# First normalisation phase of the GIN layer: node-block loads, statistics and completion counts reworked to half-block granularity

A Trainium2 kernel in raw Bass, reviewed for correctness before it was run.

## The reference

~~~python
import numpy as np
import jax
import jax.numpy as jnp
def _softmax(x, axis=-1):
    return jax.nn.softmax(x, axis=axis)
def _gelu(x):
    return jax.nn.gelu(x, approximate=True)
def _silu(x):
    return jax.nn.silu(x)
def _sigmoid(x):
    return jax.nn.sigmoid(x)
def _layernorm(x, axis=-1, eps=1e-05):
    m = jnp.mean(x, axis=axis, keepdims=True)
    v = jnp.var(x, axis=axis, keepdims=True)
    return (x - m) / jnp.sqrt(v + eps)
def _scatter_add(tgt, idx, src, axis=0):
    return tgt.at[idx].add(src)
def _segment_sum(src, seg, n):
    return jax.ops.segment_sum(src, seg, n)
kernel_name = 'mk_gnn_preln_d2_gnn_r64_d3a5fb'
def setup_inputs(seed: int=0):
    np.random.seed(seed)
    _w = jnp.asarray
    def _rec_inputs():
        import jax
        import jax.numpy as jnp
        _gk = jax.random.key(seed)
        x = -0.000202 + 1 * jax.random.normal(jax.random.fold_in(_gk, 1), (100000, 128), jnp.float32)
        src = jax.random.randint(jax.random.fold_in(_gk, 2), (25000,), 0, 100000, jnp.int32)
        dst = jnp.minimum((100000 * jax.random.uniform(jax.random.fold_in(_gk, 3), (25000,)) ** 2.0).astype(jnp.int32), 99999)
        _o = jnp.argsort(dst, stable=True)
        src = src[_o]
        dst = dst[_o]
        edge_attr_32 = 0.000196303 + 1.00016 * jax.random.normal(jax.random.fold_in(_gk, 11), (25000, 32), jnp.float32)
        return (x, src, dst, edge_attr_32)
    x, src, dst, edge_attr_32 = _rec_inputs()
    def _L0_gnn_setup():
        import jax, jax.numpy as jnp
        import numpy as np
        N_NODES = 50000
        N_EDGES = 12500
        D = 128
        EDGE_DIM = 32
        BN_EPS = 1e-05
        def _batchnorm(x, gamma, beta):
            mean = jnp.mean(x, axis=0)
            var = jnp.var(x, axis=0)
            return (x - mean) * jax.lax.rsqrt(var + BN_EPS) * gamma + beta
        key = jax.random.key(seed)
        ks = jax.random.split(key, 8)
        s_e = 1.0 / np.sqrt(EDGE_DIM)
        s_d = 1.0 / np.sqrt(D)
        return {'x': jax.random.normal(ks[0], (N_NODES, D), dtype=jnp.float32), 'edge_index': jax.random.randint(ks[1], (2, N_EDGES), 0, N_NODES, dtype=jnp.int32), 'edge_attr': jax.random.normal(ks[2], (N_EDGES, EDGE_DIM), dtype=jnp.float32), 'epsilon': jnp.zeros((1,), dtype=jnp.float32), 'We': jax.random.uniform(ks[3], (EDGE_DIM, D), jnp.float32, -s_e, s_e), 'be': jnp.zeros((D,), jnp.float32), 'W1': jax.random.uniform(ks[4], (D, D), jnp.float32, -s_d, s_d), 'b1': jnp.zeros((D,), jnp.float32), 'g1': jnp.ones((D,), jnp.float32), 'beta1': jnp.zeros((D,), jnp.float32), 'W2': jax.random.uniform(ks[5], (D, D), jnp.float32, -s_d, s_d), 'b2': jnp.zeros((D,), jnp.float32), 'g2': jnp.ones((D,), jnp.float32), 'beta2': jnp.zeros((D,), jnp.float32)}
    _L0_gnn_all = _L0_gnn_setup()
    _L0_gnn_in = {k: v for k, v in _L0_gnn_all.items() if k in ('epsilon', 'We', 'be', 'W1', 'b1', 'g1', 'beta1', 'W2', 'b2', 'g2', 'beta2')}
    del _L0_gnn_all
    def _L1_gnn_setup():
        import jax, jax.numpy as jnp
        import numpy as np
        N_NODES = 50000
        N_EDGES = 9375
        IN_CH = 128
        OUT_CH = 128
        key = jax.random.key(seed)
        k1, k2, k3, k4 = jax.random.split(key, 4)
        x = jax.random.normal(k1, (N_NODES, IN_CH), dtype=jnp.float32)
        edge_index = jax.random.randint(k2, (2, N_EDGES), 0, N_NODES, dtype=jnp.int64)
        W = jax.random.normal(k3, (OUT_CH, IN_CH), dtype=jnp.float32) * (1.0 / np.sqrt(IN_CH))
        b = jax.random.normal(k4, (OUT_CH,), dtype=jnp.float32) * 0.01
        return {'x': x, 'edge_index': edge_index, 'W': W, 'b': b}
    _L1_gnn_all = _L1_gnn_setup()
    _L1_gnn_in = {k: v for k, v in _L1_gnn_all.items() if k in ('W', 'b')}
    del _L1_gnn_all
    return {'x': x, 'src': src, 'dst': dst, 'edge_attr_32': edge_attr_32, 'L0_gnn_epsilon': _L0_gnn_in['epsilon'], 'L0_gnn_We': _L0_gnn_in['We'], 'L0_gnn_be': _L0_gnn_in['be'], 'L0_gnn_W1': _L0_gnn_in['W1'], 'L0_gnn_b1': _L0_gnn_in['b1'], 'L0_gnn_g1': _L0_gnn_in['g1'], 'L0_gnn_beta1': _L0_gnn_in['beta1'], 'L0_gnn_W2': _L0_gnn_in['W2'], 'L0_gnn_b2': _L0_gnn_in['b2'], 'L0_gnn_g2': _L0_gnn_in['g2'], 'L0_gnn_beta2': _L0_gnn_in['beta2'], 'L1_gnn_W': _L1_gnn_in['W'], 'L1_gnn_b': _L1_gnn_in['b']}
def reference(x, src, dst, edge_attr_32, L0_gnn_epsilon, L0_gnn_We, L0_gnn_be, L0_gnn_W1, L0_gnn_b1, L0_gnn_g1, L0_gnn_beta1, L0_gnn_W2, L0_gnn_b2, L0_gnn_g2, L0_gnn_beta2, L1_gnn_W, L1_gnn_b):
    import jax
    import jax.numpy as jnp
    def _L0_gnn_ref(x, edge_index, edge_attr, epsilon, We, be, W1, b1, g1, beta1, W2, b2, g2, beta2):
        import jax, jax.numpy as jnp
        import numpy as np
        N_NODES = 50000
        N_EDGES = 12500
        D = 128
        EDGE_DIM = 32
        BN_EPS = 1e-05
        def _batchnorm(x, gamma, beta):
            mean = jnp.mean(x, axis=0)
            var = jnp.var(x, axis=0)
            return (x - mean) * jax.lax.rsqrt(var + BN_EPS) * gamma + beta
        src, dst = (edge_index[0], edge_index[1])
        edge_feat = jax.nn.relu(edge_attr @ We + be)
        messages = x[src] + edge_feat
        agg = jax.ops.segment_sum(messages, dst, num_segments=x.shape[0])
        h = (1.0 + epsilon) * x + agg
        h = jax.nn.relu(_batchnorm(h @ W1 + b1, g1, beta1))
        h = jax.nn.relu(_batchnorm(h @ W2 + b2, g2, beta2))
        return h
    def _L1_gnn_ref(x, edge_index, W, b):
        import jax, jax.numpy as jnp
        import numpy as np
        N_NODES = 50000
        N_EDGES = 9375
        IN_CH = 128
        OUT_CH = 128
        row, col = (edge_index[0], edge_index[1])
        n = x.shape[0]
        deg = jax.ops.segment_sum(jnp.ones_like(row, dtype=x.dtype), row, num_segments=n)
        deg_inv_sqrt = jnp.where(deg > 0, jax.lax.rsqrt(jnp.where(deg > 0, deg, 1.0)), 0.0)
        norm = deg_inv_sqrt[row] * deg_inv_sqrt[col]
        msgs = norm[:, None] * x[col]
        agg = jax.ops.segment_sum(msgs, row, num_segments=n)
        return agg @ W.T + b
    edge_index = jnp.stack([src, dst])
    h = jnp.maximum(_layernorm(x, axis=-1), 0.0)
    x = x + _L0_gnn_ref(h, edge_index, edge_attr_32, L0_gnn_epsilon, L0_gnn_We, L0_gnn_be, L0_gnn_W1, L0_gnn_b1, L0_gnn_g1, L0_gnn_beta1, L0_gnn_W2, L0_gnn_b2, L0_gnn_g2, L0_gnn_beta2)
    h = jnp.maximum(_layernorm(x, axis=-1), 0.0)
    x = x + _L1_gnn_ref(h, edge_index, L1_gnn_W, L1_gnn_b)
    return x
_drawn_inputs = setup_inputs
def setup_inputs(seed=0):
    import zlib
    import numpy as np
    out = dict(_drawn_inputs(seed))
    spreads = {'L0_gnn_be': (0.0, 0.1),
     'L0_gnn_b1': (0.0, 0.8),
     'L0_gnn_g1': (1.0, 0.2),
     'L0_gnn_beta1': (0.0, 0.1),
     'L0_gnn_b2': (0.0, 0.8),
     'L0_gnn_g2': (1.0, 0.2),
     'L0_gnn_beta2': (0.0, 0.1)}
    factors = {'L1_gnn_b': 6.874}
    for name, (base, spread) in spreads.items():
        noise = np.random.default_rng([zlib.crc32(name.encode()), seed]).standard_normal(out[name].shape)
        drawn = base * np.exp(spread * noise) if base else spread * noise
        out[name] = jnp.asarray(drawn.astype(out[name].dtype))
    for name, factor in factors.items():
        out[name] = (out[name] * factor).astype(out[name].dtype)
    return out
~~~

## The kernel before

This version passed the check below.

Parts that the change does not touch are left out, as marked.

~~~python
import concourse.bass as bass
from concourse import mybir
from contextlib import ExitStack
def preln_gin_then_gcn(nc, x, src, dst, edge_attr, epsilon, We, be, W1, b1, g1, beta1,
                       W2, b2, g2, beta2, Wl, bl, out):
    f32, f16, i32 = mybir.dt.float32, mybir.dt.float16, mybir.dt.int32
    ALU = mybir.AluOpType
    ACT = mybir.ActivationFunctionType
    N, D = x.shape
    E, DE = edge_attr.shape
    P = 128
    J = 4
    GE = P * J
    NG = 2 * -(-E // (2 * GE))
    NTILE = NG * J
    G1, G2 = 5, 8
    GFULL = E // GE
    TFULL = E // P
    TREST = E - TFULL * P
    C = 8
    BN = P * C
    NB = -(-N // BN)
    TAIL = N - BN
    SEEN = ((NB - 1) * BN - TAIL) // C
    CN = 2 * C
    NBIG = -(-N // (P * CN))
    SEEN_BIG = (NBIG * P * CN - N) // CN
    BANK = 512
    PAD = N + G2 * P
    ROWS = out.shape[0]
    EPS = 1e-5
    QB = 9
    QW = 1 << QB
    HALVES = -(-(PAD + 1) // (QW * P))
    B = 6
    KEPT = (2, 5)
    SPILT = [u for u in range(B) if u not in KEPT]
    NKEPT = NB // B * len(KEPT)
    CUT = 34
    LAG = 4
    R = 3
    assert NB % B == 2 and NG == NBIG + 1 and (NBIG * P * CN - N) % CN == 0
    assert ROWS > PAD and (ROWS - N) % P == 0 and NG - 2 == GFULL and TREST > 0 and G1 <= G2
    assert ((NB - 1) * BN - TAIL) % C == 0 and TFULL // J == GFULL
    table = nc.dram_tensor("gin_input", (ROWS, D), f32, kind="Internal").ap()
    dis_tab = nc.dram_tensor("inv_sqrt_degree", (HALVES * P * QW, 1), f32, kind="Internal").ap()
    y1_s = nc.dram_tensor("y1_feature_major", (NB, P, BN), f32, kind="Internal").ap()
    def wait(eng, sem, value):
        if not (isinstance(value, int) and value <= 0):
            eng.wait_ge(sem, value)
    def steps(eng, n, ring, step, last, turns=1):
        full = (n - last) // ring
        for k in range(turns * ring):
            step(k // ring, k % ring)
        with eng.Fori(turns, full) as i:
            for u in range(ring):
                step(i, u)
        for k in range(full * ring, n):
            step(k // ring, k % ring)
    def moved(i, u, by, ring):
        return i + (u + by) // ring, (u + by) % ring
    def inside(k, n):
        return not isinstance(k, int) or 0 <= k < n
    def tail(k):
        return isinstance(k, int) and k == NB - 1
    def node_rows(t, k, lo=0):
        base = TAIL if tail(k) else BN * k
        return t[bass.ds(base + lo * C, (P - lo) * C), :].rearrange("(p c) d -> p (c d)", c=C)
    def kept(t, k):
        return t[:, bass.ds(k, 1), :].rearrange("p a f -> p (a f)")
    def spilled(t, k):
        return t[bass.ds(k, 1), :, :].rearrange("a p f -> p (a f)")
    def flat(t):
        return t[:, :, :].rearrange("p a f -> p (a f)")
    ctx = ExitStack()
    with ctx:
        def sem(name):
            return ctx.enter_context(nc.semaphore(name))
        def sems(name, n):
            return [sem(f"{name}{m}") for m in range(n)]
        def spilt_sems(name):
            return {u: sem(f"{name}{u}") for u in SPILT}
        def sb(name, shape, dt=f32, scope=ctx):
            return scope.enter_context(nc.sbuf_tensor(name, shape, dt))
        def ring(name, n, shape, dt=f32, scope=ctx):
            return [sb(f"{name}{m}", shape, dt, scope) for m in range(n)]
        ident = sb("ident", [P, P])
        earlier = sb("earlier", [P, P])
        trash = sb("trash", [P, G2])
        src_i = sb("src_i", [P, NG, J], i32)
        dst_i = sb("dst_i", [P, NG, J], i32)
        src_k = sb("src_k", [P, NG, J])
        dst_k = sb("dst_k", [P, NG, J])
        norm = ring("norm", 2, [P, NG, J])
        w1 = sb("w1", [D, D])
        w2 = sb("w2", [D, D])
        wlT = sb("wlT", [D, D])
        blB = sb("blB", [P, D])
        gain = sb("gain", [P, CN + J])
        sign = sb("sign", [P, 2])
        lneps = sb("lneps", [P, 1])
        cols = sb("cols", [P, 7])
        bn_s = sb("bn_s", [P, 2])
        bn_t = sb("bn_t", [P, 2])
        stat = sb("stat", [P, 2 * (NB - 1) + C, 6])
        big = sb("big", [P, max(NG * J * D + 3 * HALVES * QW, NKEPT * BN)])
        spare = big[:, NG * J * D:]
        msgs = big[:, 0:NG * J * D].rearrange("p (g f) -> p g f", g=NG)
        ykept = big[:, 0:NKEPT * BN].rearrange("p (n f) -> p n f", n=NKEPT)
        psum = [ctx.enter_context(nc.psum_tensor(f"psum{n}", [P, 2 * BANK], f32)) for n in range(4)]
        pool_go = sem("pool_go"); dve_go = sem("dve_go")
        with ExitStack() as edge_scope:
            WeB = sb("WeB", [P, J * D], f32, edge_scope)
            beB = sb("beB", [1, J * D], f32, edge_scope)
            ones = sb("ones", [1, P], f32, edge_scope)
            RN = 4
            EARLY_BIG = 2
            wide = CN * D
            assert spare.shape[1] >= 3 * wide
            xb = [t.rearrange("p (c d) -> p c d", c=CN) for t in
                  [t[:, :] for t in ring("n_x", RN - 1, [P, wide], f32, edge_scope)] + [spare[:, 2 * wide:3 * wide]]]
            n_xin = sems("n_xin", RN)
            def big_rows(t, k, lo=0):
                base = N - P * CN if isinstance(k, int) and k == NBIG - 1 else P * CN * k
                return t[bass.ds(base + lo * CN, (P - lo) * CN), :].rearrange("(p c) d -> p (c d)", c=CN)
            def load_big(sp, i, u):
                sp.dma_start(xb[u].rearrange("p c d -> p (c d)"), big_rows(x, RN * i + u)).then_inc(n_xin[u], 16)
            params = sem("params"); indices = sem("indices"); cleared = sem("cleared"); const = sem("const")
            rows_f = sem("rows_f"); turned = sem("turned"); keys = sem("keys"); placed = sem("placed"); sized = sem("sized"); emptied = sem("emptied"); wl_turned = sem("wl_turned")
            N_PARAMS = 2 * J + 4 + 1 + 7
            TA = min(P, NTILE); TB = NTILE - TA
            with ExitStack() as scope:
                wl = sb("wl", [D, D], f32, scope)
                w1_raw = sb("w1_raw", [D, D], f32, scope)
                epst = sb("epst", [P, 1], f32, scope)
                eps1 = sb("eps1", [P, 2], f32, scope)
                unit = sb("unit", [P, CN], f32, scope)
                trash_i = sb("trash_i", [P, G2], i32, scope)
                zeros = sb("zeros", [P, (ROWS - N) // P * D], f32, scope)
                idx_i = [ring(f"idx_i{n}", 2, [P, P], i32, scope) for n in range(2)]
                idx_f = [ring(f"idx_f{n}", 2, [P, P], f32, scope) for n in range(2)]
                with nc.Block() as block:
                    @block.sync
                    def _(sp):
                        sp.wait_ge(cleared, 3)
                        for n, edges in enumerate((src, dst)):
                            a, b = idx_i[n]
                            sp.dma_start(a[:, :], edges[0:TA * P].rearrange("(t e) -> t e", e=P)).then_inc(indices, 16)
                            sp.dma_start(b[0:TFULL - TA, :], edges[TA * P:TFULL * P].rearrange("(t e) -> t e", e=P)).then_inc(indices, 16)
                            sp.dma_start(b[TFULL - TA:TFULL - TA + 1, 0:TREST],
                                         edges[TFULL * P:E].rearrange("(t e) -> t e", t=1)).then_inc(indices, 16)
                        for j in range(J):
                            sp.dma_start(WeB[DE * j:DE * (j + 1), D * j:D * (j + 1)], We[:, :]).then_inc(params, 16)
                            sp.dma_start(beB[0:1, D * j:D * (j + 1)], be.rearrange("(a d) -> a d", a=1)).then_inc(params, 16)
                        sp.wait_ge(const, 9)
                        for t in (table, out):
                            sp.dma_start(t[N:ROWS, :].rearrange("(p r) d -> p (r d)", p=P), zeros[:, :]).then_inc(emptied, 16)
                        for u in range(EARLY_BIG):
                            load_big(sp, 0, u)
                        sp.wait_ge(params, 16 * N_PARAMS)
                        sp.wait_ge(emptied, 32)
                    @block.scalar
                    def _(act):
                        act.dma_start(epst[:, :], epsilon.rearrange("(a d) -> a d", a=1).broadcast_to((P, 1))).then_inc(params, 16)
                        for w, t in ((W1, w1_raw), (W2, w2), (Wl, wl)):
                            act.dma_start(t[:, :], w[:, :]).then_inc(params, 16)
                        act.dma_start(blB[:, :], bl.rearrange("(a d) -> a d", a=1).broadcast_to((P, D))).then_inc(params, 16)
                        for n, v in enumerate((b1, g1, beta1, b2, g2, beta2, bl)):
                            act.dma_start(cols[:, n:n + 1], v.rearrange("(p a) -> p a", a=1)).then_inc(params, 16)
                    @block.gpsimd
                    def _(pool):
                        pool.memset(idx_i[0][1][:, :], 0).then_inc(cleared, 1)
                        pool.memset(idx_i[1][1][:, :], 0).then_inc(cleared, 1)
                        pool.memset(WeB[:, :], 0.0).then_inc(cleared, 1)
                        pool.memset(ident[:, :], 0.0).then_inc(const, 1)
                        pool.memset(earlier[:, :], 1.0).then_inc(const, 1)
                        pool.memset(ones[:, :], 1.0).then_inc(const, 1)
                        pool.memset(zeros[:, :], 0.0).then_inc(const, 1)
                        pool.memset(lneps[:, :], EPS).then_inc(const, 1)
                        pool.iota(trash_i[:, :], pattern=[[P, G2]], base=N, channel_multiplier=1).then_inc(const, 1)
                        pool.wait_ge(const, 6)
                        pool.affine_select(out=ident[:, :], in_=ident[:, :], compare_op=ALU.not_equal, fill=1.0,
                                           base=0, pattern=[[-1, P]], channel_multiplier=1).then_inc(const, 1)
                        pool.affine_select(out=earlier[:, :], in_=earlier[:, :], compare_op=ALU.is_gt,
                                           fill=0.0, base=0, pattern=[[-1, P]], channel_multiplier=1).then_inc(const, 1)
                        pool.tensor_copy(trash[:, :], trash_i[:, :]).then_inc(const, 1)
                        pool.wait_ge(turned, 2)
                        for t in (src_k, dst_k):
                            pool.affine_select(out=t[:, GFULL:NG, :], in_=t[:, GFULL:NG, :], compare_op=ALU.is_gt,
                                               fill=float(PAD), base=E - GFULL * GE,
                                               pattern=[[-GE, NG - GFULL], [-P, J]], channel_multiplier=-1).then_inc(keys, 1)
                    @block.vector
                    def _(dve):
                        dve.wait_ge(indices, 16 * 6)
                        for n in range(2):
                            for h in range(2):
                                dve.tensor_copy(idx_f[n][h][:, :], idx_i[n][h][:, :]).then_inc(rows_f, 1)
                        dve.wait_ge(keys, 4)
                        for n, (k, i) in enumerate(((src_k, src_i), (dst_k, dst_i))):
                            dve.tensor_copy(flat(i), psum[n][:, 0:NTILE]).then_inc(placed, 1)
                            dve.tensor_copy(flat(k), psum[n][:, 0:NTILE]).then_inc(turned, 1)
                        dve.wait_ge(params, 16 * N_PARAMS)
                        dve.memset(unit[:, :], 1.0).then_inc(sized, 1)
                        dve.memset(sign[:, 1:2], 1.0).then_inc(sized, 1)
                        dve.memset(gain[:, CN:CN + J], 1.0).then_inc(sized, 1)
                        dve.tensor_scalar(eps1[:, 0:1], epst[:, :], 1.0, None, ALU.add).then_inc(sized, 1)
                        dve.wait_ge(sized, 4)
                        dve.tensor_scalar(eps1[:, 1:2], eps1[:, 0:1], 0.0, None, ALU.is_lt).then_inc(sized, 1)
                        dve.wait_ge(sized, 5)
                        dve.tensor_scalar(sign[:, 0:1], eps1[:, 1:2], -2.0, 1.0, ALU.mult, ALU.add).then_inc(sized, 1)
                        dve.wait_ge(sized, 6)
                        dve.tensor_scalar(gain[:, 0:CN], unit[:, :], eps1[:, 0:1], sign[:, 0:1], ALU.mult, ALU.mult).then_inc(sized, 1)
                        dve.tensor_scalar(w1[:, :], w1_raw[:, :], sign[:, 0:1], None, ALU.mult).then_inc(sized, 1)
                        dve.wait_ge(wl_turned, 1)
                        dve.tensor_copy(wlT[:, :], psum[2][:, 0:D]).then_inc(placed, 1)
                    @block.tensor
                    def _(pe):
                        pe.wait_ge(const, 9)
                        pe.wait_ge(rows_f, 4)
                        for n in range(2):
                            for h, t in enumerate((TA, TB)):
                                nc.tensor.transpose(psum[n][:, h * P:h * P + t], idx_f[n][h][0:t, :], ident[0:t, 0:t]).then_inc(keys, 1)
                        pe.wait_ge(params, 16 * N_PARAMS)
                        nc.tensor.transpose(psum[2][:, 0:D], wl[:, :], ident[:, :]).then_inc(wl_turned, 1)
            COLS = CN + J
            n_st = sem("n_st"); n_ch = sem("n_ch"); n_ap = sem("n_ap"); n_mn = sem("n_mn"); n_mv = sem("n_mv"); n_sd = sem("n_sd"); n_iv = sem("n_iv")
            n_rs = sem("n_rs"); n_nm = sem("n_nm"); n_h = sem("n_h"); n_out = sems("n_out", RN)
            g_ea = sems("g_ea", RN); g_gi = sem("g_gi"); g_xs = sems("g_xs", RN); g_h = sem("g_h"); g_msg = sem("g_msg")
            g_tp = sem("g_tp"); g_tc = sem("g_tc"); g_ef = sem("g_ef"); g_er = sem("g_er")
            with ExitStack() as scope:
                hb = [spare[:, v * wide:(v + 1) * wide].rearrange("p (c d) -> p c d", c=CN) for v in range(2)]
                st = ring("n_st_", RN, [P, COLS, 6], f32, scope)
                means = ring("n_means", RN, [P, COLS], f32, scope); apart = sb("n_apart", [P, COLS], f32, scope)
                within = sb("n_within", [P, COLS], f32, scope); between = sb("n_between", [P, COLS], f32, scope)
                var = ring("n_var", RN, [P, COLS], f32, scope); sd = ring("n_sd_", RN, [P, COLS], f32, scope)
                iv = ring("n_iv_", RN, [P, COLS], f32, scope)
                rs = ring("n_rs_", RN, [P, COLS], f32, scope); nm = ring("n_nm_", RN, [P, COLS], f32, scope)
                gi = ring("g_i", RN, [P, J], i32, scope); xs = ring("g_x", RN, [P, J, D], f32, scope); hs = sb("g_hs", [P, J, D], f32, scope)
                ea = ring("g_ea_", RN, [P, J, DE], f32, scope); eaT = ring("g_eaT", RN, [J * DE, P], f32, scope)
                ef = ring("g_ef_", 2, [P, J, D], f32, scope)
                eaT_p = [psum[v][:, 0:P] for v in range(RN)]
                ef_p = [psum[v][:, BANK:2 * BANK] for v in range(RN)]
                def has_block(k):
                    return inside(k, NBIG)
                def statistics_before(k):
                    return COLS * k
                def from_col(k):
                    return 0 if has_block(k) else CN
                with nc.Block() as block:
                    @block.sync
                    def _(sp):
                        def load(i, u):
                            k = RN * i + u
                            if has_block(k) and not (isinstance(k, int) and k < EARLY_BIG):
                                wait(sp, n_h, k - RN + 1)
                                if isinstance(k, int) and k == EARLY_BIG:
                                    sp.wait_ge(g_xs[0], 16 * J)
                                load_big(sp, i, u)
                            edge_features(i, u)
                            if inside(k - RN, NBIG):
                                store(i - 1, u)
                        def edge_features(i, u):
                            g = RN * i + u
                            if isinstance(g, int) and g > GFULL:
                                return
                            wait(sp, g_tp, g - RN + 1)
                            last = isinstance(g, int) and g == GFULL
                            n = TFULL - GFULL * J if last else J
                            sp.dma_start(ea[u][:, 0:n, :], edge_attr[bass.ds(GE * g, n * P), :].rearrange(
                                "(j p) d -> p j d", p=P)).then_inc(g_ea[u], 16)
                            if last:
                                sp.dma_start(ea[u][0:TREST, n, :], edge_attr[TFULL * P:E, :]).then_inc(g_ea[u], 16)
                        def store(i, u):
                            k = RN * i + u
                            wait(sp, n_h, k + 1)
                            lo = SEEN_BIG if isinstance(k, int) and k == NBIG - 1 else 0
                            sp.dma_start(big_rows(table, k, lo), hb[u % 2][lo:P].rearrange("p c d -> p (c d)")).then_inc(n_out[u], 16)
                        steps(sp, NG, RN, load, RN)
                        for k in range(NG - RN, NBIG):
                            store(k // RN, k % RN)
                        for u in range(RN):
                            sp.wait_ge(n_out[u], 16 * ((NBIG - u + RN - 1) // RN))
                    @block.gpsimd
                    def _(pool):
                        def gather(i, u):
                            g = RN * i + u
                            wait(pool, g_h, g - RN + 1)
                            pool.sem_inc(pool_go, 1)
                            pool.tensor_copy(gi[u][:, :], kept(src_i, g)).then_inc(g_gi, 1)
                            wait(pool, g_gi, g + 1)
                            pool.sem_inc(pool_go, 1)
                            for j in range(J):
                                pool.indirect_dma_start(
                                    out=xs[u][:, j, :], out_offset=None, in_=x[:, :],
                                    in_offset=bass.IndirectOffsetOnAxis(ap=gi[u][:, j:j + 1], axis=0)).then_inc(g_xs[u], 16)
                        steps(pool, NG, RN, gather, 2)
                    @block.vector
                    def _(dve):
                        def stats(i, u):
                            k = RN * i + u
                            wait(dve, n_nm, k - RN + 1)
                            if has_block(k):
                                wait(dve, n_xin[u], 16 * (i + 1))
                                for c in range(CN):
                                    dve.bn_stats(st[u][:, c, :], xb[u][:, c, :]).then_inc(n_st, 1)
                            wait(dve, g_xs[u], 16 * J * (i + 1))
                            for j in range(J):
                                dve.bn_stats(st[u][:, CN + j, :], xs[u][:, j, :]).then_inc(n_st, 1)
                        def chains(new, old):
                            if new:
                                k, u = RN * new[0] + new[1], new[1]
                                lo = from_col(k)
                                even, odd = st[u][:, lo:COLS, 0:3], st[u][:, lo:COLS, 3:6]
                                wait(dve, n_st, statistics_before(k) + COLS - lo)
                                dve.tensor_tensor(apart[:, lo:COLS], even[:, :, 1], odd[:, :, 1], ALU.subtract).then_inc(n_ap, 1)
                            if old:
                                m, v = RN * old[0] + old[1], old[1]
                                at = from_col(m)
                                wait(dve, n_sd, m + 1)
                                dve.reciprocal(iv[v][:, at:COLS], sd[v][:, at:COLS]).then_inc(n_iv, 1)
                            if new:
                                wait(dve, n_ap, k + 1)
                                dve.scalar_tensor_tensor(out=between[:, lo:COLS], in0=apart[:, lo:COLS], scalar=D / 4, in1=apart[:, lo:COLS],
                                                         op0=ALU.mult, op1=ALU.mult).then_inc(n_ch, 1)
                                dve.tensor_tensor(within[:, lo:COLS], even[:, :, 2], odd[:, :, 2], ALU.add).then_inc(n_ch, 1)
                            if old:
                                wait(dve, n_iv, m + 1)
                                dve.tensor_tensor(rs[v][:, at:COLS], gain[:, at:COLS], iv[v][:, at:COLS], ALU.mult).then_inc(n_rs, 1)
                            if new:
                                dve.tensor_tensor(means[u][:, lo:COLS], even[:, :, 1], odd[:, :, 1], ALU.add).then_inc(n_mn, 1)
                                wait(dve, n_ch, 2 * (k + 1))
                                dve.tensor_tensor(var[u][:, lo:COLS], between[:, lo:COLS], within[:, lo:COLS], ALU.add).then_inc(n_mv, 1)
                            if old:
                                wait(dve, n_rs, m + 1)
                                wait(dve, n_mn, m + 1)
                                dve.scalar_tensor_tensor(out=nm[v][:, at:COLS], in0=means[v][:, at:COLS], scalar=-0.5, in1=rs[v][:, at:COLS],
                                                         op0=ALU.mult, op1=ALU.mult).then_inc(n_nm, 1)
                        def messages(i, u):
                            g = RN * i + u
                            wait(dve, n_nm, g + 1)
                            wait(dve, g_msg, g)
                            for j in range(J):
                                m = dve.tensor_scalar(hs[:, j, :], xs[u][:, j, :], rs[u][:, CN + j:CN + j + 1], nm[u][:, CN + j:CN + j + 1],
                                                      ALU.mult, ALU.add)
                            m.then_inc(g_h, 1)
                            wait(dve, g_h, g + 1)
                            wait(dve, g_er, g + 1)
                            dve.scalar_tensor_tensor(out=kept(msgs, g), in0=flat(hs), scalar=0.0, in1=flat(ef[u % 2]),
                                                     op0=ALU.max, op1=ALU.add).then_inc(g_msg, 1)
                        def step(i, u):
                            k = RN * i + u
                            if inside(k + 2, NG):
                                stats(*moved(i, u, 2, RN))
                            chains(moved(i, u, 2, RN) if inside(k + 2, NG) else None,
                                   moved(i, u, 1, RN) if inside(k + 1, NG) else None)
                            messages(i, u)
                        stats(0, 0)
                        chains((0, 0), None)
                        chains(None, (0, 0))
                        stats(0, 1)
                        chains((0, 1), None)
                        steps(dve, NG, RN, step, RN)
                    @block.scalar
                    def _(act):
                        def root(i, u):
                            k = RN * i + u
                            lo = from_col(k)
                            wait(act, n_mv, k + 1)
                            act.activation(sd[u][:, lo:COLS], var[u][:, lo:COLS], ACT.Sqrt, bias=lneps[:, 0:1], scale=1.0 / D).then_inc(n_sd, 1)
                        def apply(i, u):
                            k = RN * i + u
                            wait(act, n_nm, k + 1)
                            if inside(k - 2, NG):
                                before = moved(i, u, -2, RN)
                                wait(act, n_out[before[1]], 16 * (before[0] + 1))
                            for c in range(CN):
                                a = act.activation(hb[u % 2][:, c, :], xb[u][:, c, :], ACT.Relu, bias=nm[u][:, c:c + 1],
                                                   scale=rs[u][:, c:c + 1])
                            a.then_inc(n_h, 1)
                        def turn(i, u):
                            wait(act, g_tp, RN * i + u + 1)
                            act.activation(eaT[u][:, :], eaT_p[u], ACT.Copy).then_inc(g_tc, 1)
                        def features(i, u):
                            g = RN * i + u
                            wait(act, g_ef, g + 1)
                            wait(act, g_msg, g - 1)
                            act.activation(flat(ef[u % 2]), ef_p[u], ACT.Relu).then_inc(g_er, 1)
                        def step(i, u):
                            k = RN * i + u
                            if has_block(k):
                                apply(i, u)
                            if inside(k + 1, NG):
                                features(*moved(i, u, 1, RN))
                            if inside(k + 2, NG):
                                turn(*moved(i, u, 2, RN))
                                root(*moved(i, u, 2, RN))
                        turn(0, 0)
                        turn(0, 1)
                        root(0, 0)
                        root(0, 1)
                        features(0, 0)
                        steps(act, NG, RN, step, RN)
                    @block.tensor
                    def _(pe):
                        def features(i, u):
                            g = RN * i + u
                            if not (isinstance(g, int) and g > GFULL):
                                extra = 16 if isinstance(g, int) and g == GFULL else 0
                                wait(pe, g_ea[u], 16 * (i + 1) + extra)
                            wait(pe, g_tc, g - RN + 1)
                            nc.tensor.transpose(eaT_p[u], flat(ea[u]), ident[:, :]).then_inc(g_tp, 1)
                            wait(pe, g_er, g - RN + 1)
                            nc.tensor.matmul(ef_p[u], ones[0:1, :], beB[0:1, :], start=True, stop=False)
                            wait(pe, g_tc, g + 1)
                            nc.tensor.matmul(ef_p[u], eaT[u][:, :], WeB[:, :], start=False, stop=True).then_inc(g_ef, 1)
                        steps(pe, NG, RN, features, 2)
        class Adding:
            def __init__(self, scope, name, target, ends, keys_f, layer, G, same, kT, tot_p):
                self.target, self.ends, self.keys_f, self.layer, self.G = target, ends, keys_f, layer, G
                self.same, self.kT, self.tot_p = same, kT, tot_p
                self.groups = NTILE // G
                self.last = E // (P * G)
                assert self.groups * G == NTILE and self.last == self.groups - 1
                self.kin = sems(name + "_kin", 2); self.compared = sem(name + "_compared"); self.cnt = sem(name + "_cnt"); self.dg = sem(name + "_dg")
                self.gp = sem(name + "_gp"); self.all = sem(name + "_all"); self.hp = sem(name + "_hp"); self.dst = sem(name + "_dst")
                self.pad = sem(name + "_pad"); self.tot = sem(name + "_tot"); self.payed = sem(name + "_payed"); self.sent = sems(name + "_sent", 2)
                self.junk = sb(name + "junk", [P, G, P], f32, scope)
                self.junk_a = ring(name + "junk_a", 2, [P, (G - 1) * P], f32, scope)
                self.count = ring(name + "count", 2, [P, G], f32, scope); self.diag = ring(name + "diag", 2, [P, G], f32, scope)
                self.both = sb(name + "both", [P, G], f32, scope); self.gap = sb(name + "gap", [P, G], f32, scope)
                self.hop = sb(name + "hop", [P, G], f32, scope); self.dest = ring(name + "dest", 2, [P, G], i32, scope)
                self.pay = ring(name + "pay", 2, [P, G, D], f32, scope)
            def keys(self, k):
                return flat(self.keys_f)[:, bass.ds(k * self.G, self.G)]
            def pairs(self, u, j, lo, hi):
                first = j * (j + 1) // 2
                return self.same[u][:, (first + lo) * P:(first + hi) * P]
            def load(self, sp, i, u):
                k = 2 * i + u
                G = self.G
                n = E - self.last * G * P if isinstance(k, int) and k == self.last else G * P
                wait(sp, self.compared, G * (k - 1))
                sp.dma_start(self.kT[u][:, 0:n], self.ends[bass.ds(G * P * k, n)].rearrange(
                    "(a e) -> a e", a=1).broadcast_to((P, n))).then_inc(self.kin[u], 16)
            def compare(self, dve, i, u):
                k = 2 * i + u
                G = self.G
                if isinstance(k, int) and k == self.last:
                    dve.memset(self.kT[u][:, E - k * G * P:G * P], PAD).then_inc(self.pad, 1)
                    dve.wait_ge(self.pad, 1)
                wait(dve, self.kin[u], 16 * (i + 1))
                wait(dve, self.tot, k - 1)
                wait(dve, self.cnt, (G - 1) * (k - 1))
                for j in range(G):
                    dve.tensor_scalar(self.pairs(u, j, 0, j + 1), self.kT[u][:, 0:(j + 1) * P],
                                      flat(self.keys_f)[:, bass.ds(k * G + j, 1)],
                                      sign[:, self.layer:self.layer + 1], ALU.is_equal, ALU.mult).then_inc(self.compared, 1)
                for j in range(G):
                    wait(dve, self.compared, G * k + j + 1)
                    dve.tensor_tensor_reduce(out=self.junk[:, j, :], in0=self.pairs(u, j, j, j + 1), in1=earlier[:, :],
                                             scale=1.0, scalar=0.0, op0=ALU.mult, op1=ALU.add,
                                             accum_out=self.diag[u][:, j:j + 1]).then_inc(self.dg, 1)
            def place(self, dve, i, u):
                k = 2 * i + u
                G = self.G
# ... lines 466 to 477 left out
            def earlier_tiles(self, act, i, u):
                k = 2 * i + u
                G = self.G
# ... lines 481 to 486 left out
            def sums(self, pe, i, u, banks=None):
                k = 2 * i + u
                G = self.G
# ... lines 490 to 518 left out
        with ExitStack() as scope:
            first = Adding(scope, "s", table, dst, dst_k, 0, G1, ring("s_same", 2, [P, G1 * (G1 + 1) // 2 * P], f32, scope),
                           ring("s_keys", 2, [P, G1 * P], i32, scope), [psum[1], psum[2]])
            RW = HALVES * P
# ... lines 523 to 605 left out
        def take_stats(dve, k, y):
            for n, part in stat_slices(k, y):
                m = dve.bn_stats(kept(stat, n), part)
            return m
        bn_chain = sem("bn_chain"); bn_root = sem("bn_root")
# ... lines 611 to 884 left out
        with ExitStack() as scope:
# ... lines 886 to 896 left out
            EARLY, LATE, LATER = R - 1, NG - 20, NG - 11
            PEEL = NG - LATE + 1
# ... lines 899 to 1054 left out
_INS = ['x', 'src', 'dst', 'edge_attr_32', 'L0_gnn_epsilon', 'L0_gnn_We', 'L0_gnn_be', 'L0_gnn_W1', 'L0_gnn_b1',
        'L0_gnn_g1', 'L0_gnn_beta1', 'L0_gnn_W2', 'L0_gnn_b2', 'L0_gnn_g2', 'L0_gnn_beta2', 'L1_gnn_W', 'L1_gnn_b']
_TRASH = 9 * 128
def kernel(**inputs):
# ... lines 1059 to 1064 left out
    for name in _INS:
        a = _np.ascontiguousarray(inputs[name])
        arrays[f"in_{name}_dram"] = a
        args.append(nc.dram_tensor(f"in_{name}_dram", a.shape, _mybir.dt.from_np(a.dtype), kind="ExternalInput").ap())
    n, d = inputs["x"].shape
    args.append(nc.dram_tensor("out_0_dram", (n + _TRASH, d), _mybir.dt.float32, kind="ExternalOutput").ap())
# ... lines 1071 to 1074 left out
~~~

## The change

The change splits each 2048-node block load of the first layer-norm phase into two column halves of eight nodes per partition. The vector engine can then start `bn_stats` on the first half while the second is still arriving. The scalar engine now signals `n_h` after each half of its normalise-and-relu pass, so the sync engine can refill the first half of a slot before the second half is released. Waits on `n_xin` and `n_h` are rescaled to two counts per block.

~~~diff
--- before.py
+++ after.py
@@ -122,10 +122,11 @@
             n_xin = sems("n_xin", RN)
             def big_rows(t, k, lo=0):
                 base = N - P * CN if isinstance(k, int) and k == NBIG - 1 else P * CN * k
                 return t[bass.ds(base + lo * CN, (P - lo) * CN), :].rearrange("(p c) d -> p (c d)", c=CN)
-            def load_big(sp, i, u):
-                sp.dma_start(xb[u].rearrange("p c d -> p (c d)"), big_rows(x, RN * i + u)).then_inc(n_xin[u], 16)
+            def load_big(sp, i, u, h):
+                part = slice(h * wide // 2, (h + 1) * wide // 2)
+                sp.dma_start(xb[u].rearrange("p c d -> p (c d)")[:, part], big_rows(x, RN * i + u)[:, part]).then_inc(n_xin[u], 16)
             params = sem("params"); indices = sem("indices"); cleared = sem("cleared"); const = sem("const")
             rows_f = sem("rows_f"); turned = sem("turned"); keys = sem("keys"); placed = sem("placed"); sized = sem("sized"); emptied = sem("emptied"); wl_turned = sem("wl_turned")
             N_PARAMS = 2 * J + 4 + 1 + 7
             TA = min(P, NTILE); TB = NTILE - TA
@@ -155,9 +156,10 @@
                         sp.wait_ge(const, 9)
                         for t in (table, out):
                             sp.dma_start(t[N:ROWS, :].rearrange("(p r) d -> p (r d)", p=P), zeros[:, :]).then_inc(emptied, 16)
                         for u in range(EARLY_BIG):
-                            load_big(sp, 0, u)
+                            for h in range(2):
+                                load_big(sp, 0, u, h)
                         sp.wait_ge(params, 16 * N_PARAMS)
                         sp.wait_ge(emptied, 32)
                     @block.scalar
                     def _(act):
@@ -251,12 +253,13 @@
                     def _(sp):
                         def load(i, u):
                             k = RN * i + u
                             if has_block(k) and not (isinstance(k, int) and k < EARLY_BIG):
-                                wait(sp, n_h, k - RN + 1)
                                 if isinstance(k, int) and k == EARLY_BIG:
                                     sp.wait_ge(g_xs[0], 16 * J)
-                                load_big(sp, i, u)
+                                for h in range(2):
+                                    wait(sp, n_h, 2 * (k - RN) + h + 1)
+                                    load_big(sp, i, u, h)
                             edge_features(i, u)
                             if inside(k - RN, NBIG):
                                 store(i - 1, u)
                         def edge_features(i, u):
@@ -271,9 +274,9 @@
                             if last:
                                 sp.dma_start(ea[u][0:TREST, n, :], edge_attr[TFULL * P:E, :]).then_inc(g_ea[u], 16)
                         def store(i, u):
                             k = RN * i + u
-                            wait(sp, n_h, k + 1)
+                            wait(sp, n_h, 2 * (k + 1))
                             lo = SEEN_BIG if isinstance(k, int) and k == NBIG - 1 else 0
                             sp.dma_start(big_rows(table, k, lo), hb[u % 2][lo:P].rearrange("p c d -> p (c d)")).then_inc(n_out[u], 16)
                         steps(sp, NG, RN, load, RN)
                         for k in range(NG - RN, NBIG):
@@ -299,10 +302,11 @@
                         def stats(i, u):
                             k = RN * i + u
                             wait(dve, n_nm, k - RN + 1)
                             if has_block(k):
-                                wait(dve, n_xin[u], 16 * (i + 1))
                                 for c in range(CN):
+                                    if c % C == 0:
+                                        wait(dve, n_xin[u], 32 * i + 16 * (c // C + 1))
                                     dve.bn_stats(st[u][:, c, :], xb[u][:, c, :]).then_inc(n_st, 1)
                             wait(dve, g_xs[u], 16 * J * (i + 1))
                             for j in range(J):
                                 dve.bn_stats(st[u][:, CN + j, :], xs[u][:, j, :]).then_inc(n_st, 1)
@@ -375,9 +379,10 @@
                                 wait(act, n_out[before[1]], 16 * (before[0] + 1))
                             for c in range(CN):
                                 a = act.activation(hb[u % 2][:, c, :], xb[u][:, c, :], ACT.Relu, bias=nm[u][:, c:c + 1],
                                                    scale=rs[u][:, c:c + 1])
-                            a.then_inc(n_h, 1)
+                                if c % C == C - 1:
+                                    a.then_inc(n_h, 1)
                         def turn(i, u):
                             wait(act, g_tp, RN * i + u + 1)
                             act.activation(eaT[u][:, :], eaT_p[u], ACT.Copy).then_inc(g_tc, 1)
                         def features(i, u):
~~~

## The check

The check is the build for the chip, then a run in the instruction-level simulator with its race detector on. The run must end, and the outputs must be finite and agree with the reference within bounds. The ways it can end:

A. it passes
B. a data race: two accesses to the same memory (SBUF, PSUM or DRAM) that nothing orders, a PSUM bank conflict among them
C. a semaphore race: a wait that different increments can meet, or an increment or clear that is not ordered with a wait and can change what the wait sees
D. deadlock or hang: instructions wait on each other for ever, whether the build finds the cycle, the simulator stops, or the run times out
E. NaN or inf turns up in an output or on the way
F. wrong values: finite, but they differ from the reference by more than the check allows
G. a read of memory that was never written or still holds another tile's data, or an access out of bounds
H. the build refuses the kernel: no space, an operand or instruction that the hardware rules do not allow, or a check of the builder such as low-precision accumulation
I. the chip stops the program with an error

## The review, before the run

The constants are D=128, C=8, CN=16, `wide`=2048, NBIG=49, NG=50 and RN=4. `steps` peels blocks 0–3, loops i=1..11, then peels 44–49.

**Shapes.** `part` is columns 0:1024 or 1024:2048 of the flattened `p (c d)` view, so h=0 holds c=0..7 and h=1 holds c=8..15. This matches `c // C` in `stats` and `c % C == C - 1` in `apply`. The DRAM side is sliced the same way, including the last block's shifted base. The two halves write disjoint bytes and cover the slot. Safe.

**`n_h`.** Only ACT increments it, in program order, twice per block: 2k+1 after c=7 and 2k+2 after c=15. The reload of block k waits for `2 * (k - RN) + h + 1`. For k=4 that is 1 and 2, the two halves of block 0. For k=2 and 3 the values are at most 0 and are skipped, which is right for fresh slots. `store` waits for `2 * (k + 1)`, the whole block. Safe.

**Refilling `xb[u]`.** The readers of the old half are `bn_stats` and the ACT relu. ACT starts `apply` only after `n_nm`, which follows all of that block's statistics. The `n_h` wait therefore covers both readers.

**`hb` and `n_out`.** `apply` still waits for the store of k-2. The store still reads the full block after the second `n_h` count. Safe.

**Deadlock.** SP now blocks between the two halves, but the second wait needs the same `apply` of k-RN as the old single wait did. No new cycle appears.

**`n_st`.** The increment count per block is unchanged, so the `chains` waits still hold.

**`n_xin[u]`.** This deserves the least trust. Both halves end in `.then_inc(n_xin[u], 16)` on the same semaphore, and both can be in flight together. For blocks 0 and 1 the early loop issues them back to back. For k=2 and 3 both `n_h` waits are skipped. For later k the only thing between them is a wait on ACT's next eight activations, which says nothing about whether the first DMA has landed.

The reader waits with `wait(dve, n_xin[u], 32 * i + 16 * (c // C + 1))`. At c=0, i=0, that is `n_xin[0] >= 16`, while 32 counts are outstanding from two DMAs. A mixture such as 9 counts from h=0 and 7 from h=1 meets it. In that case `bn_stats(st[u][:, 0, :], xb[u][:, 0, :])` may read columns that have not landed.

Sharing the SP queue does not help. The Trainium skill's page "DMA: Bandwidth & Descriptors" says completion is not FIFO per issuing engine, that an intermediate count does not say which bytes have landed, and that two in-flight DMAs need separate semaphores. The same threshold recurs as 32i+16 on every trip.

The wait at c=8, for 32i+32, is sound because it needs the full sum. The previous version had one load in flight per slot semaphore. Elsewhere in the visible code, several DMAs on one semaphore are awaited only at their total: `g_xs` at 16·J, `indices` at 16·6, `params` at 16·N_PARAMS, `emptied` at 32 and `g_ea` with its extra 16. The new intermediate threshold is the only one of its kind in the code shown.

The detector should object at this wait, since two unordered increments can each satisfy it. It could instead report the following SBUF read against the DMA write. It would pass only if DMAs of one queue were taken to complete in order. Values would probably come out right under in-order simulation, so a numerical failure is unlikely to show first. A cure is a separate semaphore per half, each waited at 16·(i+1).

**Numerics and build.** The arithmetic is unchanged, and the slices are contiguous 4 KiB rows over 128 partitions.

Chances: A 13%, B 9%, C 72%, D 1%, E 1%, F 1%, G 1%, H 1%, I 1%.

Forecast: C

## The result

The version failed with a semaphore race.

~~~text
SemaphoreRace: DVE (I-636) waits for semaphore $102 n_xin0 >= 16, which can be met by SP (I-70) (incremented it to 16) and also by SP (I-71) (incremented it to 32): on hardware the wait may pass after either.
~~~

## The repair

A later version passed the same check. Against the failing version:

~~~diff
--- before.py
+++ after.py
@@ -113,25 +113,25 @@
             WeB = sb("WeB", [P, J * D], f32, edge_scope)
             beB = sb("beB", [1, J * D], f32, edge_scope)
             ones = sb("ones", [1, P], f32, edge_scope)
             RN = 4
             EARLY_BIG = 2
             wide = CN * D
             assert spare.shape[1] >= 3 * wide
             xb = [t.rearrange("p (c d) -> p c d", c=CN) for t in
                   [t[:, :] for t in ring("n_x", RN - 1, [P, wide], f32, edge_scope)] + [spare[:, 2 * wide:3 * wide]]]
-            n_xin = sems("n_xin", RN)
+            n_xin = [sems(f"n_xin{h}_", RN) for h in range(2)]
             def big_rows(t, k, lo=0):
                 base = N - P * CN if isinstance(k, int) and k == NBIG - 1 else P * CN * k
                 return t[bass.ds(base + lo * CN, (P - lo) * CN), :].rearrange("(p c) d -> p (c d)", c=CN)
             def load_big(sp, i, u, h):
                 part = slice(h * wide // 2, (h + 1) * wide // 2)
-                sp.dma_start(xb[u].rearrange("p c d -> p (c d)")[:, part], big_rows(x, RN * i + u)[:, part]).then_inc(n_xin[u], 16)
+                sp.dma_start(xb[u].rearrange("p c d -> p (c d)")[:, part], big_rows(x, RN * i + u)[:, part]).then_inc(n_xin[h][u], 16)
             params = sem("params"); indices = sem("indices"); cleared = sem("cleared"); const = sem("const")
             rows_f = sem("rows_f"); turned = sem("turned"); keys = sem("keys"); placed = sem("placed"); sized = sem("sized"); emptied = sem("emptied"); wl_turned = sem("wl_turned")
             N_PARAMS = 2 * J + 4 + 1 + 7
             TA = min(P, NTILE); TB = NTILE - TA
             with ExitStack() as scope:
                 wl = sb("wl", [D, D], f32, scope)
                 w1_raw = sb("w1_raw", [D, D], f32, scope)
                 epst = sb("epst", [P, 1], f32, scope)
                 eps1 = sb("eps1", [P, 2], f32, scope)
@@ -299,19 +299,19 @@
                         steps(pool, NG, RN, gather, 2)
                     @block.vector
                     def _(dve):
                         def stats(i, u):
                             k = RN * i + u
                             wait(dve, n_nm, k - RN + 1)
                             if has_block(k):
                                 for c in range(CN):
                                     if c % C == 0:
-                                        wait(dve, n_xin[u], 32 * i + 16 * (c // C + 1))
+                                        wait(dve, n_xin[c // C][u], 16 * (i + 1))
                                     dve.bn_stats(st[u][:, c, :], xb[u][:, c, :]).then_inc(n_st, 1)
                             wait(dve, g_xs[u], 16 * J * (i + 1))
                             for j in range(J):
                                 dve.bn_stats(st[u][:, CN + j, :], xs[u][:, j, :]).then_inc(n_st, 1)
                         def chains(new, old):
                             if new:
                                 k, u = RN * new[0] + new[1], new[1]
                                 lo = from_col(k)
                                 even, odd = st[u][:, lo:COLS, 0:3], st[u][:, lo:COLS, 3:6]
~~~

## Why

**The fault.** `load_big` now issues two DMAs per block, one for each column half. Both end in the same `.then_inc(n_xin[u], 16)`. The reader tries to tell them apart by value: `wait(dve, n_xin[u], 32 * i + 16 * (c // C + 1))`. At c=0 it treats the count 32i+16 as proof that half 0 has landed.

The numbers in the message fix the trip. For slot 0 the thresholds are 16 and 32 at i=0, then 48 and 64 at i=1. A wait on `n_xin0 >= 16` is therefore the one at i=0, c=0.

The increments that take the count to 16 and to 32 are the first two loads into slot 0. Those are `load_big(sp, 0, u, h)` with u=0 and h=0, 1, issued in the first block's loop `for u in range(EARLY_BIG)`. Nothing waits between them. SP ends that block on `params` and `emptied`, not on `n_xin`.

Both DMAs may thus be in flight when DVE waits for 16. If the 16 is a mixture of counts from both halves, columns 0:1024 of the slot may be incomplete. `bn_stats(st[u][:, 0, :], xb[u][:, 0, :])` reads the first 128 of those columns. The detector names both increments as able to meet the wait, which is what it prints.

By the code, the pattern repeats. For blocks 2 and 3 the `n_h` values are at most 0, so both waits are skipped. From block 4 on, the wait between the halves is on ACT's progress with the old block, not on the landing of half 0. The message reports only the first place; that the later trips would be reported too is not run.

The wait at c=8, for 32i+32, is sound. It is the sum of everything issued to that slot so far, so no proper subset of the increments can meet it.

**The repair.** Three lines work together:

- `n_xin = [sems(f"n_xin{h}_", RN) for h in range(2)]` gives each half of each slot its own semaphore.
- `.then_inc(n_xin[h][u], 16)` sends each half's completion to its own semaphore.
- `wait(dve, n_xin[c // C][u], 16 * (i + 1))` waits for the running total of that one semaphore.

Only one load per semaphore can now be outstanding. The next load into the same half of the slot sits behind `wait(sp, n_h, 2 * (k - RN) + h + 1)`. ACT raises `n_h` only after waiting on `n_nm`, and `n_nm` follows the statistics and so DVE's wait. Hence 16·(i+1) can be met only by the intended load, and only when all 16 of its counts are in.

This is a cure and not a silencing: the half-block overlap stays, and the wait now implies that the bytes have landed. The repair contains no other lines. The doubled `n_h` counts in `apply`, `store` and `load` were left as they were, and the repaired version passed with them, so they had no part in this failure.

A smaller edit would keep one semaphore and wait once for `32 * (i + 1)` before c=0. It would give up the early start on half 0 (not run).

**Not settled.** The runs do not show whether values would have been wrong in the simulator, or whether a data race on `xb` would also have been reported. They also do not show whether the split makes the kernel faster.

## On a chip

It could do harm on a chip: `bn_stats` over the first eight nodes per partition may read bytes that have not landed, which gives wrong means and variances without any error. This rests on the Trainium skill's page "DMA: Bandwidth & Descriptors", which says DMAs of one issuing engine need not complete in order and reports stale partitions on trn2 when two in-flight DMAs shared a semaphore. This kernel was not run on a chip.

## The review in hindsight

The forecast was right, and the deciding step was to set the threshold against what is outstanding: "At c=0, i=0, that is `n_xin[0] >= 16`, while 32 counts are outstanding from two DMAs." The message names that same semaphore, threshold and pair of increments. The review also saw that the `n_h` wait between the halves orders nothing about the first half's landing, and it proposed the cure that was later used.

There is one slip. The review says `steps` "loops i=1..11, then peels 44–49". With `full` = (50 − 4) // 4 = 11 and the final peel starting at `full * ring` = 44, the loop must cover i=1..10, blocks 4 to 43. Otherwise blocks 44 to 47 would run twice. The slip does not touch the conclusion, because the race is already there at i=0.

## What to carry to other kernels

When one DMA is split into pieces so that a consumer can start early, give each piece its own semaphore. If the pieces can be in flight together, a wait for part of the sum on a shared semaphore does not say which piece has landed, even if one engine issues the pieces in order. For every wait on a DMA semaphore, add up all increments, landed or still in flight, that may count by the time it passes: if the threshold is below that sum, look for what orders the completion of the earlier DMAs before the issue of the later ones. Where two DMAs share a semaphore, check whether a wait placed between their issues orders completion of the first, or merely the release of the buffer.
